# Transformer block with modulated norms, QK-normalised attention and a gated MLP

A Trainium2 kernel in raw Bass, and a series of changes to it. Each change is traced through the code, then its result is given.

The kernel treats eight batches of 256 tokens with 144 channels, using raw engine blocks and hand-placed semaphores. For each batch Pool normalises and modulates the tokens, DVE splits values into fp16 high and low parts, PE transposes and multiplies, and ACT evaluates squares, logarithms and exponentials; a second phase handles the MLP for two batches at a time. A `Steps` object turns a batch number and a step name into a semaphore value, so a wait is right only if each batch raises the semaphore once per name. When `flag` is 1, a `pre` pass over all batches first computes each row's score maximum, negated and scaled, into `shift`, sharing `z`, `xst`, `kT[0]`, `qT[0]` and `ps_x` with the main `prep` pass.

## The inputs

The reference program's inputs, by name, type and shape:

~~~text
x: float32 [8, 256, 144]
cond_1152: float32 [8, 144]
L0_cond_w_mod: float32 [144, 864]
L0_cond_b_mod: float32 [864]
L0_cond_w_qkv: float32 [144, 432]
L0_cond_b_qkv: float32 [432]
L0_cond_g_q: float32 [9]
L0_cond_g_k: float32 [9]
L0_cond_w_proj: float32 [144, 144]
L0_cond_b_proj: float32 [144]
L0_cond_w1: float32 [144, 576]
L0_cond_b1: float32 [576]
L0_cond_w2: float32 [576, 144]
L0_cond_b2: float32 [144]
~~~

## The kernel

This version passes the check below. Parts that the changes do not touch are left out, as marked.

~~~python
from contextlib import ExitStack
import concourse.bass as bass
from concourse import mybir
F32 = mybir.dt.float32
F16 = mybir.dt.float16
I32 = mybir.dt.int32
ACT = mybir.ActivationFunctionType
ALU = mybir.AluOpType
AX = mybir.AxisListType
ds = bass.ds
B, N, H = 8, 256, 144
NH, HD = 16, 9
MLP = 4 * H
P = 128
I = N // P
QKV = 3 * H
EPS = 1e-6
JG = 4
SLOT = 32
NC = 4
CW = H // NC
KR = 3 * CW + 2
HT = H // 2
FT = 120
NF = 5
FW = [FT, FT, FT, FT, MLP - 4 * FT]
U = 8
XS, WS = 2.0 ** 4, 2.0 ** 8
QS = 2.0 ** 12
UNSCALE = 1.0 / (XS * WS)
SAFE_BOUND = 60.0
HALF_STEP = -0.5
MODS = 8
A1, A2, B1, B2, GA, GM, GAB, GMB = range(MODS)
class Steps:
    def __init__(self, sem, names):
        self.sem, self.names = sem, names.split()
    def after(self, b, name):
        return b * len(self.names) + (self.names.index(name) + 1)
class Prep:
    def __init__(self, sem, tag):
        self.pool = Steps(sem(tag + "_pool"), "z0 z1 za xm xg")
        self.gain = Steps(sem(tag + "_gain"), "sh qg")
        self.dve = Steps(sem(tag + "_dve"), "xhi xlo xT ssum n1 n2 rstd kn qn khi klo qhi qlo "
                         "qT0 qT1 qT2 qT3 qT4 qT5 qT6 qT7")
        self.act = Steps(sem(tag + "_act"), "sq v ln y0 kT")
        self.pe = Steps(sem(tag + "_pe"), "xT qkv kT qT")
def build(nc, x, cT, w_mod, b_mod, w_qkv, g_q, g_k, w_proj, b_proj, w1, w2, b2, ident, lo_rows, out):
    with ExitStack() as ctx:
        def sb(name, shape, dt=F32):
            return ctx.enter_context(nc.sbuf_tensor(name, shape, dt))
        def sem(name):
            return ctx.enter_context(nc.semaphore(name))
        id32 = sb("id32", [P, P])
        id16 = sb("id16", [P, P], F16)
        lo_row = sb("lo_row", [KR, 1])
        eps = sb("eps", [P, 1])
        c_sb = sb("c_sb", [HT, 2, B])
        c_e = sb("c_e", [HT, 2, B])
        c_s = sb("c_s", [HT, 2, B])
        bm_sb = sb("bm_sb", [B, 6 * H])
        bias2 = sb("bias2", [B, 2, H])
        mod = sb("mod", [B, 6 * H])
        mrow = sb("mrow", [B, MODS, H])
        mbc = sb("mbc", [P, B, MODS * H])
        gqk = sb("gqk", [P, 2, HD])
        gp = sb("gp", [P, HD])
        gneg = sb("gneg", [P, HD])
        gabs = sb("gabs", [P, HD])
        gmax = sb("gmax", [P, 1])
        gsafe = sb("gsafe", [P, 1])
        ginv = sb("ginv", [P, 1])
        gbc = sb("gbc", [P, NH, HD])
        escale = sb("escale", [P, 1])
        flagf = sb("flagf", [P, 1])
        flag = sb("flag", [P, 1], I32)
        wq_f = sb("wq_f", [KR, NC, QKV])
        wq_m = sb("wq_m", [KR, NC, 2 * NH])
        wq_h = sb("wq_h", [KR, NC, QKV], F16)
        wq = sb("wq", [KR, NC, QKV], F16)
        w1s = sb("w1s", [KR, NC, MLP], F16)
        w2_sb = sb("w2_sb", [FT, NF, H])
        wp_sb = sb("wp_sb", [HT, 2, H])
# ... lines 84 to 91 left out
        xa = sb("xa", [P, I, H])
        xm = sb("xm", [P, I, H])
        xst = sb("xst", [P, I * NC, P], F16)
        xT = sb("xT", [KR, NC, N], F16)
        sq = sb("sq", [P, I, 2 * H])
        ssum = sb("ssum", [P, I * 2 * NH])
# ... lines 98 to 112 left out
        NP = 4
# ... lines 114 to 121 left out
        NB = B // 2
        T = 2 * I
# ... lines 124 to 132 left out
        z2m = sb("z2m", [P, T, H])
        zst = sb("zst", [P, T * NC, P], F16)
        late = sb("late", [P, B * MODS * H])
        mflat = late[0:1, :].rearrange("p (b m) -> p b m", b=B)
        w1_f = late[0:KR, 0:NC * MLP].rearrange("p (c n) -> p c n", c=NC)
        w1_h = late[0:KR, NC * MLP:NC * MLP * 3 // 2].bitcast(F16).rearrange("p (c n) -> p c n", c=NC)
        at = 0
        hT, zT, yo = [], [], []
        for i in range(2):
            hT.append(late[0:FT, at:at + NF * T * P].rearrange("p (f n) -> p f n", f=NF))
            at += NF * T * P
            zT.append(late[0:KR, at:at + NC * T * P // 2].bitcast(F16).rearrange("p (c n) -> p c n", c=NC))
            at += NC * T * P // 2
            yo.append(late[:, at:at + T * H].rearrange("p (b n) -> p b n", b=2))
            at += T * H
        yg = late[:, at:at + T * H].rearrange("p (b n) -> p b n", b=2)
        ps_s = ctx.enter_context(nc.psum_tensor("ps_s", [P, 4, 512], F32))
        ps_o = ctx.enter_context(nc.psum_tensor("ps_o", [P, 2, 512], F32))
        ps_x = ctx.enter_context(nc.psum_tensor("ps_x", [P, 2, 512], F32))
        def bank16(i, c=4):
            return ps_x[:, i, :].bitcast(F16).rearrange("p (c n) -> p c n", c=c)
# ... lines 154 to 156 left out
        zeroed = sem("zeroed")
        ones_set = sem("ones_set")
        mod_bc = sem("mod_bc")
        w1_made = sem("w1_made")
        set_dve = Steps(sem("set_dve"), "eps id16 gp gneg gabs gmax gsafe ginv gbc escale flagf flag c1 c2 c_s "
                        "mean centred wq_h wq mod mA mB mG mGB "
                        "n1 n2 rstd")
        stat = sem("stat")
        set_act = Steps(sem("set_act"), "c_e ln y0")
        set_pe = sem("set_pe")
        pre = Prep(sem, "pre")
        gen_pe = sem("gen_pe")
        gen_max = sem("gen_max")
        gen_dve = Steps(sem("gen_dve"), "s0 hi r1 mid r2 lo")
        prep = Prep(sem, "prep")
        scored = sem("scored")
        exped = sem("exped")
        summed = sem("summed")
        o_out = sem("o_out")
        post_pe = Steps(sem("post_pe"), "otok och proj")
        post_dve = Steps(sem("post_dve"), "rden o och xt x1 bn0 bn1 bs")
        kept = sem("kept")
        ln2_dve = Steps(sem("ln2_dve"), "z0 z1 z2 z3 za zm zhi zlo zT0 zT1")
        stat2 = sem("stat2")
        root_dve = Steps(sem("root_dve"), "n1 n2 rstd")
        root_act = Steps(sem("root_act"), "ln y0")
        ln2_pe = Steps(sem("ln2_pe"), "zT0 zT1")
        res_pool = sem("res_pool")
        hid_pe = sem("hid_pe")
        gelued = sem("gelued")
        y_pe = sem("y_pe")
        fin_dve = Steps(sem("fin_dve"), "yg0 yo0 yg1 yo1")
        stored = [sem(f"stored{i}") for i in range(2)]
        block = ctx.enter_context(nc.Block())
        def xb(b):
            return xall[:, ds(b, 1), :].rearrange("p o (i c) -> p (o i) c", i=I)
        def mb(b, k):
            return mbc[:, ds(b, 1), k * H:(k + 1) * H].broadcast_to([P, I, H])
        def is_later(b, S=prep):
            return S is prep and (not isinstance(b, int) or b > 0)
        def two_before(b):
            return not isinstance(b, int) or b > 1
        def needs_max(eng):
            eng.wait_ge(set_dve.sem, set_dve.after(0, "flag"))
            return eng.value_load(flag[0:1, 0:1], min_val=0, max_val=1)
        @block.sync
        def _(sp):
            sp.dma_start(c_sb[:], cT).then_inc(ld_c, 16)
            sp.dma_start(wm_sb, w_mod).then_inc(ld_wm, 16)
            sp.dma_start(xall[:], x.rearrange("b (p i) c -> p b (i c)", i=I)).then_inc(ld_x, 16)
            sp.dma_start(lo_row[:], lo_rows).then_inc(ld_wq, 16)
            sp.dma_start(w2_sb[:], w2).then_inc(ld_w, 16)
            sp.dma_start(wp_sb[:], w_proj).then_inc(ld_w, 16)
            sp.wait_ge(set_dve.sem, set_dve.after(0, "mGB"))
            sp.dma_start(mflat, mrow[:].rearrange("b m h -> b (m h)")).then_inc(ld_flat, 16)
            sp.wait_ge(mod_bc, B)
            sp.dma_start(w1_f, w1).then_inc(ld_w1, 16)
            for k in range(NB):
                sp.wait_ge(fin_dve.sem, fin_dve.after(k, "yo1"))
                sp.dma_start(out[2 * k:2 * k + 2].rearrange("b (p i) c -> p b (i c)", i=I),
                             yo[k % 2]).then_inc(stored[k % 2], 16)
            for i in range(2):
                sp.wait_ge(stored[i], 16 * NB // 2)
        @block.gpsimd
        def _(pool):
            for t in (xst, qst, kst, zst, shift):
                nc.gpsimd.memset(t[:].bitcast(F32), 0.0).then_inc(zeroed, 1)
            for i in range(2):
                nc.gpsimd.memset(v[i][:], 0.0).then_inc(zeroed, 1)
                nc.gpsimd.memset(qT[i][:].bitcast(F32), 0.0).then_inc(zeroed, 1)
            pool.wait_ge(zeroed, 9)
            nc.gpsimd.memset(xst[:, :, 3 * CW:KR], XS).then_inc(ones_set, 1)
            nc.gpsimd.memset(zst[:, :, 3 * CW:KR], XS).then_inc(ones_set, 1)
            nc.gpsimd.memset(kst[:, :, 3 * HD:3 * HD + 3], QS).then_inc(ones_set, 1)
            for i in range(2):
                nc.gpsimd.memset(v[i][:, :, :, HD:HD + 1], 1.0).then_inc(ones_set, 1)
            pool.wait_ge(ld_flat, 16)
            for b in range(B):
                nc.gpsimd.partition_broadcast(mbc[:, b, :], mflat[:, b, :], P).then_inc(mod_bc, 1)
            pool.wait_ge(set_dve.sem, set_dve.after(0, "rstd"))
            pool.wait_ge(mod_bc, B)
            def norm(b, S):
                if is_later(b, S):
                    pool.wait_ge(S.pool.sem, S.pool.after(b - 1, "za"))
                nc.gpsimd.tensor_tensor(z[:], xb(b), mv[:, ds(b * I, I), 0:1].broadcast_to([P, I, H]),
                                        ALU.subtract).then_inc(S.pool.sem, 1)
                pool.wait_ge(S.pool.sem, S.pool.after(b, "z0"))
                nc.gpsimd.tensor_tensor(z[:], z[:], rstd[:, ds(b * I, I)].unsqueeze(2).broadcast_to([P, I, H]),
                                        ALU.mult).then_inc(S.pool.sem, 1)
                if is_later(b, S):
                    pool.wait_ge(S.pool.sem, S.pool.after(b - 1, "xm"))
                pool.wait_ge(S.pool.sem, S.pool.after(b, "z1"))
                nc.gpsimd.tensor_tensor(xa[:], z[:], mb(b, A1), ALU.mult).then_inc(S.pool.sem, 1)
                pool.wait_ge(S.pool.sem, S.pool.after(b, "za"))
                if is_later(b, S):
                    pool.wait_ge(S.dve.sem, S.dve.after(b - 1, "xlo"))
                nc.gpsimd.tensor_tensor(xm[:], xa[:], mb(b, B1), ALU.add).then_inc(S.pool.sem, 1)
                if S is prep:
                    nc.gpsimd.tensor_tensor(xb(b), xb(b), mb(b, GAB), ALU.add).then_inc(S.pool.sem, 1)
                else:
                    nc.gpsimd.memset(z[:, 0, :], 0.0).then_inc(S.pool.sem, 1)
            def gains(b, S):
                if is_later(b, S):
                    pool.wait_ge(S.pe.sem, S.pe.after(b - 1, "qT"))
                nc.gpsimd.tensor_copy(qst[:, :, 3 * HD:3 * HD + 3],
                                      shift[:, ds(b, 1), :].rearrange("p o (t s) -> p (o t) s", s=3)
                                      ).then_inc(S.gain.sem, 1)
                pool.wait_ge(S.dve.sem, S.dve.after(b, "qn"))
                if is_later(b, S):
                    pool.wait_ge(S.dve.sem, S.dve.after(b - 1, "qlo"))
                nc.gpsimd.tensor_tensor(qg[:], qn[:], gbc[:].rearrange("p (o h) d -> p o (h d)", o=1)
                                        .broadcast_to([P, I, H]), ALU.mult).then_inc(S.gain.sem, 1)
            with pool.If(needs_max(pool) == 1):
                with pool.Fori(0, B) as b:
                    pool.wait_ge(gen_dve.sem, gen_dve.after(b - 1, "lo"))
                    norm(b, pre)
                    gains(b, pre)
            norm(0, prep)
            norm(1, prep)
            gains(0, prep)
            pool.wait_ge(ld_w1, 16)
            nc.gpsimd.tensor_scalar(w1_f, w1_f, WS, None, ALU.mult).then_inc(w1_made, 1)
            pool.wait_ge(w1_made, 1)
            nc.gpsimd.tensor_scalar(w1_h, w1_f, lo_row[:, 0:1], None, ALU.mult).then_inc(w1_made, 1)
            pool.wait_ge(w1_made, 2)
            nc.gpsimd.tensor_tensor(w1s[:], w1_f, w1_h, ALU.subtract).then_inc(w1_made, 1)
            def keep(n):
                pool.wait_ge(post_dve.sem, post_dve.after(n, "x1"))
                nc.gpsimd.tensor_copy(xb(n), x1[:]).then_inc(kept, 1)
            norm(2, prep)
            gains(1, prep)
            with pool.Fori(2, B - 1) as b:
                norm(b + 1, prep)
                gains(b, prep)
                keep(b - 2)
            gains(B - 1, prep)
            for n in range(B - 3, B):
                keep(n)
            pool.wait_ge(kept, B)
            for k in range(NB):
                pool.wait_ge(ln2_dve.sem, ln2_dve.after(k, "z3"))
                xk = xall[:, 2 * k:2 * k + 2, :].rearrange("p b (i c) -> p b i c", i=I)
                gk = mbc[:, 2 * k:2 * k + 2, GMB * H:(GMB + 1) * H].unsqueeze(2).broadcast_to([P, 2, I, H])
                nc.gpsimd.tensor_tensor(xk, xk, gk, ALU.add).then_inc(res_pool, 1)
        @block.scalar
        def _(act):
            act.dma_start(wq_f[:], w_qkv).then_inc(ld_wq, 16)
            act.dma_start(bm_sb[:], b_mod.rearrange("(o c) -> o c", o=1).broadcast_to([B, 6 * H])).then_inc(ld_b, 16)
            act.dma_start(bias2[:, 0, :], b_proj.rearrange("(o c) -> o c", o=1).broadcast_to([B, H])).then_inc(ld_b, 16)
# ... lines 306 to 316 left out
            nc.scalar.activation(y0[:], ly[:], ACT.Exp, scale=-0.5).then_inc(set_act.sem, 1)
            def squares(b, S, par):
                act.wait_ge(S.pe.sem, S.pe.after(b, "qkv"))
                if is_later(b, S):
                    act.wait_ge(S.dve.sem, S.dve.after(b - 1, "ssum"))
                nc.scalar.activation(sq[:], ps_x[:, :, 0:2 * H], ACT.Square, scale=UNSCALE / 3.0).then_inc(S.act.sem, 1)
                if S is prep and two_before(b):
                    act.wait_ge(summed, (b - 1) * U)
                if S is pre or isinstance(b, int):
                    act.wait_ge(ones_set, 5)
                nc.scalar.activation(v[par][:, :, :, 0:HD],
                                     ps_x[:, :, 2 * H:3 * H].rearrange("p i (h d) -> p i h d", d=HD),
                                     ACT.Copy, scale=UNSCALE).then_inc(S.act.sem, 1)
            def roots(b, S):
                act.wait_ge(S.dve.sem, S.dve.after(b, "ssum"))
                nc.scalar.activation(qly[:], ssum[:], ACT.Ln, bias=eps[:, 0:1]).then_inc(S.act.sem, 1)
                act.wait_ge(S.act.sem, S.act.after(b, "ln"))
                if is_later(b, S):
                    act.wait_ge(S.dve.sem, S.dve.after(b - 1, "rstd"))
                nc.scalar.activation(qy0[:], qly[:], ACT.Exp, scale=-0.5).then_inc(S.act.sem, 1)
            def k_out(b, S, par):
                act.wait_ge(S.pe.sem, S.pe.after(b, "kT"))
                if S is prep and two_before(b):
                    act.wait_ge(scored, (b - 1) * U)
                nc.scalar.activation(kT[par][:], bank16(0), ACT.Copy).then_inc(S.act.sem, 1)
            with act.If(needs_max(act) == 1):
                with act.Fori(0, B) as b:
                    act.wait_ge(gen_dve.sem, gen_dve.after(b - 1, "lo"))
                    squares(b, pre, 0)
                    roots(b, pre)
                    k_out(b, pre, 0)
            squares(0, prep, 0)
            roots(0, prep)
            k_out(0, prep, 0)
            def exponentials(n, u):
                act.wait_ge(scored, n * U + u + 1)
                if is_later(n) or u >= NP:
                    act.wait_ge(summed, n * U + (u - NP + 1))
                nc.scalar.activation(pT[u % NP].rearrange("p g n -> p (g n)"),
                                     ps_s[:, 2 * (u % 2):2 * (u % 2) + 2, :].rearrange("p a n -> p (a n)"),
                                     ACT.Exp, scale=escale[:, 0:1]).then_inc(exped, 1)
            def output(n, j, par):
                act.wait_ge(summed, n * U + (2 * j + 2))
                nc.scalar.activation(oT[par][:, j, :], ps_o[:, j % 2, 0:N], ACT.Copy).then_inc(o_out, 1)
            def iteration(n, par, first=False, last=False):
                exponentials(n, 0)
                if not first:
                    output(n - 1, 3, 1 - par)
                exponentials(n, 1)
                exponentials(n, 2)
                if not last:
                    squares(n + 1, prep, 1 - par)
                output(n, 0, par)
                exponentials(n, 3)
                if not last:
                    roots(n + 1, prep)
                exponentials(n, 4)
                output(n, 1, par)
                exponentials(n, 5)
                exponentials(n, 6)
                output(n, 2, par)
                if not last:
                    k_out(n + 1, prep, 1 - par)
# ... lines 380 to 398 left out
        def _(dve):
            D = set_dve
            def done(name):
                dve.wait_ge(D.sem, D.after(0, name))
# ... lines 403 to 420 left out
            nc.vector.tensor_scalar(escale[:], gsafe[:], 1.0 / (3.0 * QS * QS), None, ALU.mult).then_inc(D.sem, 1)
            nc.vector.tensor_scalar(flagf[:], gmax[:], SAFE_BOUND / 3.0, None, ALU.is_gt).then_inc(D.sem, 1)
            done("flagf")
            nc.vector.tensor_copy(flag[:], flagf[:]).then_inc(D.sem, 1)
# ... lines 425 to 433 left out
            done("mean")
            nc.vector.scalar_tensor_tensor(wh, wq_m[:].unsqueeze(3).broadcast_to([KR, NC, 2 * NH, HD]), -1.0 / HD, wh,
                                           ALU.mult, ALU.add).then_inc(D.sem, 1)
            done("centred")
# ... lines 438 to 445 left out
            m3 = mod[:].rearrange("b (a k h) -> b a k h", a=2, k=3)
            nc.vector.tensor_scalar(mrow[:, A1:A1 + 2, :], m3[:, :, 1, :], 1.0, XS, ALU.add, ALU.mult).then_inc(D.sem, 1)
            nc.vector.tensor_scalar(mrow[:, B1:B1 + 2, :], m3[:, :, 0, :], XS, None, ALU.mult).then_inc(D.sem, 1)
            nc.vector.tensor_copy(mrow[:, GA:GA + 2, :], m3[:, :, 2, :]).then_inc(D.sem, 1)
            nc.vector.tensor_tensor(mrow[:, GAB:GAB + 2, :], m3[:, :, 2, :], bias2[:], ALU.mult).then_inc(D.sem, 1)
# ... lines 451 to 459 left out
            def stack(b, S):
                dve.wait_ge(S.pool.sem, S.pool.after(b, "xm"))
                if is_later(b, S):
                    dve.wait_ge(S.pe.sem, S.pe.after(b - 1, "xT"))
                xc = xm[:].rearrange("p i (c w) -> p (i c) w", w=CW)
                slots = xst[:, :, 0:3 * CW].rearrange("p t (s w) -> p t s w", w=CW)
                if not is_later(b, S):
                    dve.wait_ge(ones_set, 5)
                nc.vector.tensor_copy(slots[:, :, 0:3:2, :], xc.unsqueeze(2).broadcast_to([P, I * NC, 2, CW])
                                      ).then_inc(S.dve.sem, 1)
                dve.wait_ge(S.dve.sem, S.dve.after(b, "xhi"))
                nc.vector.tensor_tensor(slots[:, :, 1, :], xc, slots[:, :, 0, :], ALU.subtract).then_inc(S.dve.sem, 1)
            def xT_out(b, S):
                dve.wait_ge(S.pe.sem, S.pe.after(b, "xT"))
                if is_later(b, S):
                    dve.wait_ge(S.pe.sem, S.pe.after(b - 1, "qkv"))
                nc.vector.tensor_copy(xT[:], bank16(0)[0:KR]).then_inc(S.dve.sem, 1)
            def norm_qk(b, S):
                dve.wait_ge(S.act.sem, S.act.after(b, "sq"))
                nc.vector.tensor_reduce(ssum[:], sq[:].rearrange("p i (h d) -> p (i h) d", d=HD), AX.X, ALU.add
                                        ).then_inc(S.dve.sem, 1)
                dve.wait_ge(S.act.sem, S.act.after(b, "y0"))
                newton(nc, dve, S.dve, b, qnt, qy0, ssum[:], qrs)
                dve.wait_ge(S.dve.sem, S.dve.after(b, "rstd"))
                r = qrs[:].rearrange("p (i k h) -> p i k h", i=I, k=2)
                for k, t in ((1, kn), (0, qn)):
                    if k == 0 and is_later(b, S):
                        dve.wait_ge(S.gain.sem, S.gain.after(b - 1, "qg"))
                    nc.vector.tensor_tensor(t[:].rearrange("p i (h d) -> p i h d", d=HD),
                                            ps_x[:, :, k * H:(k + 1) * H].rearrange("p i (h d) -> p i h d", d=HD),
                                            r[:, :, k, :].unsqueeze(3).broadcast_to([P, I, NH, HD]), ALU.mult
                                            ).then_inc(S.dve.sem, 1)
                if is_later(b, S):
                    dve.wait_ge(S.pe.sem, S.pe.after(b - 1, "kT"))
                dve.wait_ge(S.dve.sem, S.dve.after(b, "kn"))
                kh = kn[:].rearrange("p i (h d) -> p (i h) d", d=HD)
                slots = kst[:, :, 0:3 * HD].rearrange("p t (s d) -> p t s d", d=HD)
                nc.vector.tensor_copy(slots[:, :, 0:2, :], kh.unsqueeze(2).broadcast_to([P, I * NH, 2, HD])
                                      ).then_inc(S.dve.sem, 1)
                dve.wait_ge(S.dve.sem, S.dve.after(b, "khi"))
                nc.vector.tensor_tensor(slots[:, :, 2, :], kh, slots[:, :, 0, :], ALU.subtract).then_inc(S.dve.sem, 1)
            def split_q(b, S):
                dve.wait_ge(S.gain.sem, S.gain.after(b, "qg"))
                qh = qg[:].rearrange("p i (h d) -> p (i h) d", d=HD)
                slots = qst[:, :, 0:3 * HD].rearrange("p t (s d) -> p t s d", d=HD)
                nc.vector.tensor_copy(slots[:, :, 0:3:2, :], qh.unsqueeze(2).broadcast_to([P, I * NH, 2, HD])
                                      ).then_inc(S.dve.sem, 1)
                dve.wait_ge(S.dve.sem, S.dve.after(b, "qhi"))
                nc.vector.tensor_tensor(slots[:, :, 1, :], qh, slots[:, :, 0, :], ALU.subtract).then_inc(S.dve.sem, 1)
            def q_out(b, S, par):
                dve.wait_ge(S.pe.sem, S.pe.after(b, "qT"))
                if S is prep and two_before(b):
                    dve.wait_ge(scored, (b - 1) * U)
                for half in range(2):
                    for g in range(4):
                        rows = slice(SLOT * g, SLOT * (g + 1))
                        js = slice(2 * half, 2 * half + 2)
                        nc.vector.tensor_copy(qT[par][rows, js, g, :], bank16(1)[rows, js, :]).then_inc(S.dve.sem, 1)
            def maxima(b):
                for m in range(I * NH // 2):
                    dve.wait_ge(gen_pe, b * (I * NH // 2) + m + 1)
                    nc.vector.tensor_reduce(rmax[:, 2 * m:2 * m + 2], ps_x[:, m % 2, :].rearrange("p (h n) -> p h n", h=2),
                                            AX.X, ALU.max).then_inc(gen_max, 1)
                dve.wait_ge(gen_max, (b + 1) * (I * NH // 2))
                part = shift[:, ds(b, 1), :].rearrange("p o (t s) -> p (o t) s", s=3)
                nc.vector.tensor_scalar(sres[:], rmax[:], -1.0 / QS, None, ALU.mult).then_inc(gen_dve.sem, 1)
                for s, (name, made) in enumerate((("s0", "hi"), ("r1", "mid"), ("r2", "lo"))):
                    dve.wait_ge(gen_dve.sem, gen_dve.after(b, name))
                    nc.vector.tensor_copy(part[:, :, s], sres[:]).then_inc(gen_dve.sem, 1)
                    if s < 2:
                        dve.wait_ge(gen_dve.sem, gen_dve.after(b, made))
                        nc.vector.tensor_tensor(sres[:], sres[:], part[:, :, s], ALU.subtract).then_inc(gen_dve.sem, 1)
            with dve.If(needs_max(dve) == 1):
                with dve.Fori(0, B) as b:
                    stack(b, pre)
                    xT_out(b, pre)
                    norm_qk(b, pre)
                    split_q(b, pre)
                    q_out(b, pre, 0)
                    maxima(b)
            stack(0, prep)
            xT_out(0, prep)
            norm_qk(0, prep)
            split_q(0, prep)
            q_out(0, prep, 0)
            def normalise(n):
                dve.wait_ge(post_pe.sem, post_pe.after(n, "otok"))
                ot = ps_x[:].rearrange("p i (h s) -> p (i h) s", s=SLOT)
                nc.vector.reciprocal(rden[:], ot[:, :, HD]).then_inc(post_dve.sem, 1)
                dve.wait_ge(post_dve.sem, post_dve.after(n, "rden"))
                nc.vector.tensor_tensor(o_tok[:], ot[:, :, 0:HD], rden[:].unsqueeze(2).broadcast_to([P, I * NH, HD]),
                                        ALU.mult).then_inc(post_dve.sem, 1)
            def residual(n):
                dve.wait_ge(post_pe.sem, post_pe.after(n, "och"))
                nc.vector.tensor_copy(o_ch[:], ps_x[0:HT, 0, :].rearrange("p (c n) -> p c n", c=2)).then_inc(post_dve.sem, 1)
                dve.wait_ge(post_pe.sem, post_pe.after(n, "proj"))
                nc.vector.tensor_tensor(xt[:], ps_x[:, 1, 0:I * H].rearrange("p (i c) -> p i c", i=I), mb(n, GA),
                                        ALU.mult).then_inc(post_dve.sem, 1)
                dve.wait_ge(post_dve.sem, post_dve.after(n, "xt"))
                dve.wait_ge(prep.pool.sem, prep.pool.after(n, "xg"))
                dve.wait_ge(kept, n)
                nc.vector.tensor_tensor(x1[:], xb(n), xt[:], ALU.add).then_inc(post_dve.sem, 1)
                dve.wait_ge(post_dve.sem, post_dve.after(n, "x1"))
                for i in range(I):
                    nc.vector.bn_stats(bst2[:, i, :], x1[:, i, :]).then_inc(post_dve.sem, 1)
                dve.wait_ge(post_dve.sem, post_dve.after(n, "bn1"))
                nc.vector.tensor_copy(bst[:, ds(n * I, I), :], bst2[:]).then_inc(post_dve.sem, 1)
            def iteration(n, par, first=False, last=False):
                if not last:
                    stack(n + 1, prep)
                    xT_out(n + 1, prep)
                    norm_qk(n + 1, prep)
                if not first:
                    normalise(n - 1)
                if not last:
                    split_q(n + 1, prep)
                    q_out(n + 1, prep, 1 - par)
                if not first:
                    residual(n - 1)
# ... lines 579 to 585 left out
            def norm2(k):
                L = ln2_dve
                def made(name, k=k):
                    dve.wait_ge(L.sem, L.after(k, name))
# ... lines 590 to 595 left out
                def m2(r):
                    return mbc[:, 2 * k:2 * k + 2, r * H:(r + 1) * H].unsqueeze(2).broadcast_to([P, 2, I, H])
                def by_batch(t):
                    return t[:].rearrange("p (b i) c -> p b i c", i=I)
                nc.vector.tensor_tensor(by_batch(z2a), by_batch(z2), m2(A2), ALU.mult).then_inc(L.sem, 1)
                made("za")
                nc.vector.tensor_tensor(by_batch(z2m), by_batch(z2a), m2(B2), ALU.add).then_inc(L.sem, 1)
                made("zm")
                if k:
                    dve.wait_ge(ln2_pe.sem, ln2_pe.after(k - 1, "zT1"))
                zc = z2m[:].rearrange("p t (c w) -> p (t c) w", w=CW)
                slots = zst[:, :, 0:3 * CW].rearrange("p t (s w) -> p t s w", w=CW)
                nc.vector.tensor_copy(slots[:, :, 0:3:2, :], zc.unsqueeze(2).broadcast_to([P, T * NC, 2, CW])
                                      ).then_inc(L.sem, 1)
                made("zhi")
                nc.vector.tensor_tensor(slots[:, :, 1, :], zc, slots[:, :, 0, :], ALU.subtract).then_inc(L.sem, 1)
                for h in range(2):
                    dve.wait_ge(ln2_pe.sem, ln2_pe.after(k, f"zT{h}"))
                    if k >= 2:
                        dve.wait_ge(hid_pe, NF * (k - 1))
                    nc.vector.tensor_copy(zT[k % 2][:, 2 * h:2 * h + 2, :], bank16(h, 2)[0:KR]).then_inc(L.sem, 1)
            dve.wait_ge(post_dve.sem, post_dve.after(B - 1, "bs"))
            for t in range(B * I):
# ... lines 619 to 642 left out
        def _(pe):
# ... lines 644 to 651 left out
            def transpose_x(b, S):
                pe.wait_ge(S.dve.sem, S.dve.after(b, "xlo"))
                for c in range(NC):
                    for i in range(I):
                        tr = nc.tensor.transpose(bank16(0)[0:KR, c, i * P:(i + 1) * P], xst[:, i * NC + c, 0:KR], id16[:])
                tr.then_inc(S.pe.sem, 1)
            def make_qkv(b, S):
                pe.wait_ge(S.dve.sem, S.dve.after(b, "xT"))
                for i in range(I):
                    for c in range(NC):
                        mm = nc.tensor.matmul(ps_x[:, i, 0:QKV], xT[:, c, i * P:(i + 1) * P], wq[:, c, :],
                                              start=(c == 0), stop=(c == NC - 1))
                mm.then_inc(S.pe.sem, 1)
            def transpose_heads(b, S, st, bank):
                for j in range(JG):
                    for i in range(I):
                        tr = nc.tensor.transpose(bank16(bank)[:, j, i * P:(i + 1) * P],
                                                 st[:, i * NH + 4 * j:i * NH + 4 * j + 4, :].rearrange("p h s -> p (h s)"),
                                                 id16[:])
                tr.then_inc(S.pe.sem, 1)
            def qkv_used(b, S):
                pe.wait_ge(S.act.sem, S.act.after(b, "v"))
                pe.wait_ge(S.dve.sem, S.dve.after(b, "qn"))
            def transpose_k(b, S):
                pe.wait_ge(S.dve.sem, S.dve.after(b, "klo"))
                transpose_heads(b, S, kst, 0)
            def transpose_q(b, S):
                pe.wait_ge(S.dve.sem, S.dve.after(b, "qlo"))
                pe.wait_ge(S.gain.sem, S.gain.after(b, "sh"))
                transpose_heads(b, S, qst, 1)
            with pe.If(needs_max(pe) == 1):
                with pe.Fori(0, B) as b:
                    pe.wait_ge(gen_dve.sem, gen_dve.after(b - 1, "lo"))
                    transpose_x(b, pre)
                    make_qkv(b, pre)
                    qkv_used(b, pre)
                    transpose_k(b, pre)
                    transpose_q(b, pre)
                    pe.wait_ge(pre.act.sem, pre.act.after(b, "kT"))
                    pe.wait_ge(pre.dve.sem, pre.dve.after(b, "qT7"))
                    for m in range(I * NH // 2):
                        if m >= 2:
                            pe.wait_ge(gen_max, b * (I * NH // 2) + (m - 1))
                        i, h = divmod(2 * m, NH)
                        for g in range(2):
                            j, r = divmod(h + g, 4)
                            mm = nc.tensor.matmul(ps_x[:, m % 2, g * N:(g + 1) * N], qT[0][:, j, r, i * P:(i + 1) * P],
                                                  kT[0][:, j, :], start=True, stop=True)
                        mm.then_inc(gen_pe, 1)
            transpose_x(0, prep)
            make_qkv(0, prep)
            qkv_used(0, prep)
            transpose_k(0, prep)
            transpose_q(0, prep)
            def scores(n, u, par):
                j, i = divmod(u, 2)
                if u == 0:
                    pe.wait_ge(prep.act.sem, prep.act.after(n, "kT"))
                    pe.wait_ge(prep.dve.sem, prep.dve.after(n, "qT3"))
                if u == 4:
                    pe.wait_ge(prep.dve.sem, prep.dve.after(n, "qT7"))
                if is_later(n) or u >= 2:
                    pe.wait_ge(exped, n * U + (u - 1))
                for a in range(2):
                    mm = nc.tensor.matmul(ps_s[:, 2 * (u % 2) + a, :], kT[par][:, j, i * P:(i + 1) * P],
                                          qT[par][:, j, 2 * a:2 * a + 2, :], start=True, stop=True)
                mm.then_inc(scored, 1)
            def values(n, u, par):
                j, i = divmod(u, 2)
                pe.wait_ge(exped, n * U + (u + 1))
                if i == 0 and (is_later(n) or j >= 2):
                    pe.wait_ge(o_out, n * JG + (j - 1))
                for g in range(4):
                    mm = nc.tensor.matmul(ps_o[SLOT * g:SLOT * (g + 1), j % 2, 0:N], v[par][:, i, 4 * j + g, :],
                                          pT[u % NP][:, g, :], start=(i == 0), stop=(i == I - 1))
                mm.then_inc(summed, 1)
            def transpose_o(n, par):
                pe.wait_ge(o_out, (n + 1) * JG)
                for i in range(I):
                    for j in range(JG):
                        tr = nc.tensor.transpose(ps_x[:, i, j * P:(j + 1) * P], oT[par][:, j, i * P:(i + 1) * P], id32[:])
                tr.then_inc(post_pe.sem, 1)
            def transpose_o_tok(n):
                pe.wait_ge(post_dve.sem, post_dve.after(n, "o"))
                ov = o_tok[:].rearrange("p (i h) d -> p i (h d)", i=I)
                for c in range(2):
                    for i in range(I):
                        tr = nc.tensor.transpose(ps_x[0:HT, 0, c * N + i * P:c * N + (i + 1) * P],
                                                 ov[:, i, c * HT:(c + 1) * HT], id32[:])
                tr.then_inc(post_pe.sem, 1)
            def project(n):
                pe.wait_ge(post_dve.sem, post_dve.after(n, "och"))
                for i in range(I):
                    for c in range(2):
                        mm = nc.tensor.matmul(ps_x[:, 1, i * H:(i + 1) * H], o_ch[:, c, i * P:(i + 1) * P], wp_sb[:, c, :],
                                              start=(c == 0), stop=(c == 1))
                mm.then_inc(post_pe.sem, 1)
            def iteration(n, par, first=False, last=False):
# ... lines 750 to 763 left out
                if not last:
                    qkv_used(n + 1, prep)
                else:
                    pe.wait_ge(post_dve.sem, post_dve.after(n - 2, "xt"))
                if not first:
# ... lines 769 to 801 left out
            def transpose_z(k):
                pe.wait_ge(ln2_dve.sem, ln2_dve.after(k, "zlo"))
                if k == 0:
                    pe.wait_ge(post_dve.sem, post_dve.after(B - 1, "xt"))
                for h in range(2):
                    if k:
                        pe.wait_ge(ln2_dve.sem, ln2_dve.after(k - 1, f"zT{h}"))
                    for c in range(2):
                        for t in range(T):
                            tr = nc.tensor.transpose(bank16(h, 2)[0:KR, c, t * P:(t + 1) * P],
                                                     zst[:, t * NC + 2 * h + c, 0:KR], id16[:])
                    tr.then_inc(ln2_pe.sem, 1)
            transpose_z(0)
# ... lines 815 to 837 left out
def newton(nc, dve, steps, b, t, y, var, result):
    nc.vector.scalar_tensor_tensor(t[:], y[:], HALF_STEP, y[:], ALU.mult, ALU.mult).then_inc(steps.sem, 1)
    dve.wait_ge(steps.sem, steps.after(b, "n1"))
    nc.vector.scalar_tensor_tensor(t[:], var, EPS, t[:], ALU.add, ALU.mult).then_inc(steps.sem, 1)
    dve.wait_ge(steps.sem, steps.after(b, "n2"))
    nc.vector.scalar_tensor_tensor(result[:], t[:], 1.5, y[:], ALU.add, ALU.mult).then_inc(steps.sem, 1)
def kernel(**inputs):
# ... lines 845 to 847 left out
    def f(name):
        return np.ascontiguousarray(np.asarray(inputs[name]))
    def stacked(w, bias):
        n = w.shape[1]
        a = np.zeros((KR, NC, n), w.dtype)
        for s in range(3):
            a[s * CW:(s + 1) * CW] = w.reshape(NC, CW, n).transpose(1, 0, 2)
        a[3 * CW:, 0] = bias
        return a
    def halves(w):
        return np.ascontiguousarray(w.reshape(2, HT, -1).transpose(1, 0, 2))
    w2 = f("L0_cond_w2")
    w2p = np.zeros((NF * FT, H), w2.dtype)
    w2p[:MLP] = w2
    lo_rows = np.zeros((KR, 1), np.float32)
    lo_rows[2 * CW:3 * CW] = 1.0
    lo_rows[KR - 1] = 1.0
    arrays = {
        "x": f("x"),
# ... lines 867 to 881 left out
    args = [nc.dram_tensor("in_" + n, a.shape, mybir.dt.from_np(a.dtype), kind="ExternalInput").ap()
            for n, a in arrays.items()]
    out = nc.dram_tensor("out", (B, N, H), F32, kind="ExternalOutput").ap()
# ... lines 885 to 888 left out
~~~

## The check

Each version is built for the chip and then run in the instruction-level simulator with its race detector on. The run must end, and the outputs must be finite and agree with the reference within bounds. A version can fail by a data race (a PSUM bank conflict among them), a semaphore race, a deadlock, NaN or inf, wrong values, a read of memory that it has not written, or a refusal by the build. The simulator fills memory that was never written with NaN and refuses most reads of bytes that still belong to an earlier tile.

## Change 1, to the kernel above

~~~diff
--- before.py
+++ after.py
@@ -39,7 +39,7 @@
         return b * len(self.names) + (self.names.index(name) + 1)
 class Prep:
     def __init__(self, sem, tag):
-        self.pool = Steps(sem(tag + "_pool"), "z0 z1 za xm xg")
+        self.pool = Steps(sem(tag + "_pool"), "z0 z1 za xm" + (" xg" if tag == "prep" else ""))
         self.gain = Steps(sem(tag + "_gain"), "sh qg")
         self.dve = Steps(sem(tag + "_dve"), "xhi xlo xT ssum n1 n2 rstd kn qn khi klo qhi qlo "
                          "qT0 qT1 qT2 qT3 qT4 qT5 qT6 qT7")
@@ -253,8 +253,6 @@
                 nc.gpsimd.tensor_tensor(xm[:], xa[:], mb(b, B1), ALU.add).then_inc(S.pool.sem, 1)
                 if S is prep:
                     nc.gpsimd.tensor_tensor(xb(b), xb(b), mb(b, GAB), ALU.add).then_inc(S.pool.sem, 1)
-                else:
-                    nc.gpsimd.memset(z[:, 0, :], 0.0).then_inc(S.pool.sem, 1)
             def gains(b, S):
                 if is_later(b, S):
                     pool.wait_ge(S.pe.sem, S.pe.after(b - 1, "qT"))
~~~

The change drops "xg" from the pool step names when Prep is made with tag "pre", and drops the memset of z[:, 0, :] that norm ran as that step. Two things are to be checked: whether the increments norm makes on pre.pool.sem in each batch equal the names that pre.pool.after counts, and whether every remaining wait on "xg" goes through prep alone.

`Steps.after` returns `b * len(self.names)` plus the position of the name. Under tag "pre" the list is `z0 z1 za xm`, and `norm(b, pre)` issues four instructions that raise `S.pool.sem`: two into `z[:]`, one into `xa[:]`, one into `xm[:]`. Its own waits ask for 4b+1, 4b+2 and 4b+3, and `stack(b, pre)` asks for 4b+4, each the count at which that step has finished. Under "prep" five names meet five increments, the fifth being the `GAB` add. The counts agree, whether `needs_max` runs the block or skips it.

The printed wait on "xg" stands in `residual` as `prep.pool.after(n, "xg")`, and that list keeps the name.

The removed memset fed no reader, because the next `norm` writes all of `z[:]`. Pool waits for "za", the last read of `z`, before it issues the `xm` add. That order holds between batches, where Pool also waits for `gen_dve.after(b - 1, "lo")`, and on leaving the loop.

Verdict: it passes the check.

Result: the version passed the check.

## Change 2, on top of change 1

~~~diff
--- before.py
+++ after.py
@@ -28,7 +28,7 @@
 XS, WS = 2.0 ** 4, 2.0 ** 8
 QS = 2.0 ** 12
 UNSCALE = 1.0 / (XS * WS)
-SAFE_BOUND = 60.0
+SAFE_BOUND = -1.0
 HALF_STEP = -0.5
 MODS = 8
 A1, A2, B1, B2, GA, GM, GAB, GMB = range(MODS)
@@ -39,7 +39,7 @@
         return b * len(self.names) + (self.names.index(name) + 1)
 class Prep:
     def __init__(self, sem, tag):
-        self.pool = Steps(sem(tag + "_pool"), "z0 z1 za xm" + (" xg" if tag == "prep" else ""))
+        self.pool = Steps(sem(tag + "_pool"), "z0 z1 za xm xg")
         self.gain = Steps(sem(tag + "_gain"), "sh qg")
         self.dve = Steps(sem(tag + "_dve"), "xhi xlo xT ssum n1 n2 rstd kn qn khi klo qhi qlo "
                          "qT0 qT1 qT2 qT3 qT4 qT5 qT6 qT7")
~~~

The change lowers SAFE_BOUND from 60.0 to -1.0, which bears on the flag read by needs_max, and gives both Prep objects the same five pool step names. Two things are to be checked: whether prep's first batch reuses shared buffers such as xst and ps_x only after pre's last accesses, and whether norm raises pre.pool.sem in each batch by the number of names pre.pool.after counts.

In DVE's stream `stack(0, prep)`, which rewrites `xst`, stands behind `maxima` of batch 7. `xT_out` had waited for the transposes that read `xst`, and `maxima` waits for `gen_max`, so the reads of `ps_x` are over. PE's `transpose_x(0, prep)` waits for prep's "xlo", issued after that. The handover is ordered, if the loop ends.

`flagf` tests `gmax` against -1/3; a maximum of absolute values (steps `gabs gmax`) exceeds it, so the block runs. `pre.pool` has five names, but `norm(b, pre)` raises its semaphore four times, since only `if S is prep` holds a fifth increment.

Batch 0 uses the values 1 to 4 and completes. In batch 1 `z0` lifts the count to 5, and Pool waits for `after(1, "z0")`, which is 6. The sixth increment belongs to `z1`, behind that wait. DVE's `stack` wants 9 there; PE's `transpose_x` wants 23 on `pre.dve`, which stands at 21; ACT's `squares` wants 6 on `pre.pe`, which stands at 4. SP waits for `fin_dve`. Every engine is stuck.

Verdict: it deadlocks.

Result: the version deadlocked.

~~~text
DeadlockException: Deadlock detected!
simulate(): machine quiescent with 23 timeline(s) still parked — deadlock:
  core 0 I-1626: parked on DeviceAcquire { device: Engine { engine: PE, component: WAIT_STAGE }, role: OTHER, parts: DeviceParts { mask: 65535, mode: 0 } }
  core 0 I-1626: parked on SemWait { wait: SyncWait { sync_type: semaphore, id: 120, ant_name: Some("pre_dve"), wait_mode: sem_ge_reg, wait_value: None, wait_reg: Some("PE_tmp_1623") }, receive_overhead_ns: 29 }
  core 0 I-1627: parked on DeviceAcquire { device: Engine { engine: PE, component: WAIT_STAGE }, role: OTHER, parts: DeviceParts { mask: 65535, mode: 0 } }
  core 0 I-1628: parked on DeviceAcquire { device: Engine { engine: PE, component: WAIT_STAGE }, role: OTHER, parts: DeviceParts { mask: 65535, mode: 0 } }
[cut]
~~~

## Change 3, to the kernel above

~~~diff
--- before.py
+++ after.py
@@ -225,8 +225,8 @@
                 nc.gpsimd.memset(v[i][:], 0.0).then_inc(zeroed, 1)
                 nc.gpsimd.memset(qT[i][:].bitcast(F32), 0.0).then_inc(zeroed, 1)
             pool.wait_ge(zeroed, 9)
-            nc.gpsimd.memset(xst[:, :, 3 * CW:KR], XS).then_inc(ones_set, 1)
-            nc.gpsimd.memset(zst[:, :, 3 * CW:KR], XS).then_inc(ones_set, 1)
+            nc.gpsimd.memset(xst[:, :, 3 * CW:KR], 1.0).then_inc(ones_set, 1)
+            nc.gpsimd.memset(zst[:, :, 3 * CW:KR], 1.0).then_inc(ones_set, 1)
             nc.gpsimd.memset(kst[:, :, 3 * HD:3 * HD + 3], QS).then_inc(ones_set, 1)
             for i in range(2):
                 nc.gpsimd.memset(v[i][:, :, :, HD:HD + 1], 1.0).then_inc(ones_set, 1)
~~~

The change fills columns 3 * CW to KR of xst and zst with 1.0 in place of XS. Two things are to be checked: whether ones_set still reaches the count of five that stack and squares wait for, and whether those columns carry the scale that the bias rows of wq and w1s need for results to be right after unscaling.

Five memsets raise `ones_set`: those of `xst`, `zst` and `kst`, and two of `v`. The diff alters only the value written by the first two, and both still carry `.then_inc(ones_set, 1)`. `stack` and `squares` wait for 5 and get 5.

`stack` writes only `xst[:, :, 0:3 * CW]`, and `norm2` only the same columns of `zst`, so columns 108 and 109 keep the memset value. The data beside them is scaled: `mrow` carries `XS` in its `A1:A1 + 2` and `B1:B1 + 2` rows, so `xm` and `z2m` are 16 times the modulated tokens. `stacked` puts the bias in rows `3 * CW:` of chunk 0, in the same array as the weights, and `w1_f` is multiplied by `WS` over all its rows.

One accumulation thus adds 16 times the product with the weights and 1 times the bias. No later common factor suits both: `UNSCALE` divides by `XS * WS`, which restores the product and leaves one sixteenth of the bias. The q, k, v and hidden values come from arrays of this layout, `wq_f` and `w1_f` with `KR` rows, so whatever bias they carry is shrunken, and the output is wrong.

Verdict: it gives wrong values.

Result: the version gave wrong values.

~~~text
output 0 (8, 256, 144): relative error 1.256e-01 (under 2e-2 is asked for); farthest at (2, 98, 104): -0.33037787675857544 for 0.5942519307136536
~~~

## Change 4, to the kernel above

~~~diff
--- before.py
+++ after.py
@@ -28,7 +28,7 @@
 XS, WS = 2.0 ** 4, 2.0 ** 8
 QS = 2.0 ** 12
 UNSCALE = 1.0 / (XS * WS)
-SAFE_BOUND = 60.0
+SAFE_BOUND = -1.0
 HALF_STEP = -0.5
 MODS = 8
 A1, A2, B1, B2, GA, GM, GAB, GMB = range(MODS)
@@ -271,6 +271,7 @@
                     pool.wait_ge(gen_dve.sem, gen_dve.after(b - 1, "lo"))
                     norm(b, pre)
                     gains(b, pre)
+                pool.wait_ge(gen_dve.sem, gen_dve.after(B - 1, "lo"))
             norm(0, prep)
             norm(1, prep)
             gains(0, prep)
@@ -345,6 +346,7 @@
                     squares(b, pre, 0)
                     roots(b, pre)
                     k_out(b, pre, 0)
+                act.wait_ge(gen_dve.sem, gen_dve.after(B - 1, "lo"))
             squares(0, prep, 0)
             roots(0, prep)
             k_out(0, prep, 0)
@@ -537,6 +539,7 @@
                     split_q(b, pre)
                     q_out(b, pre, 0)
                     maxima(b)
+                dve.wait_ge(gen_dve.sem, gen_dve.after(B - 1, "lo"))
             stack(0, prep)
             xT_out(0, prep)
             norm_qk(0, prep)
@@ -698,6 +701,7 @@
                             mm = nc.tensor.matmul(ps_x[:, m % 2, g * N:(g + 1) * N], qT[0][:, j, r, i * P:(i + 1) * P],
                                                   kT[0][:, j, :], start=True, stop=True)
                         mm.then_inc(gen_pe, 1)
+                pe.wait_ge(gen_dve.sem, gen_dve.after(B - 1, "lo"))
             transpose_x(0, prep)
             make_qkv(0, prep)
             qkv_used(0, prep)
~~~

The change lowers SAFE_BOUND to -1.0 and ends the needs_max block of four engines with a wait on gen_dve.sem for the last batch's "lo". Two things are to be checked: whether each pre semaphore rises per batch by the number of its step names, and whether that wait orders every pre access to z, xst, kT[0], qT[0] and ps_x before prep reuses them.

`flagf` tests `gmax`, a maximum of absolute values, against -1/3, so the block runs. Per batch `norm(b, pre)` raises `pre.pool.sem` five times for five names, the memset of `z[:, 0, :]` being the fifth, and `gains` raises its semaphore twice for two. DVE gives 2 in `stack`, 1 in `xT_out`, 8 in `norm_qk`, 2 in `split_q` and 8 in `q_out`, 21 for 21 names. ACT gives 5 of 5, PE 4 of 4, and `maxima` 6 of 6, so `gen_dve` reaches the awaited 48.

That last "lo" follows `gen_max` at 128, which ends the reads of `ps_x`. Those reductions waited for `gen_pe`, so the matmuls that read `kT[0]` and `qT[0]` are finished, and these had waited for the writes "kT" and "qT7". `xT_out` had waited for the readers of `xst`. For `z`, the memset precedes the `qst` copy on Pool. The Trainium skill's GPSIMD Engine Reference says a core starts its next instruction when its share of the last is finished, so "sh", which `transpose_q` awaits, covers the memset. `prep` reuses settled buffers.

Verdict: it passes the check.

Result: the version passed the check.
